# A change to a kernel

A Trainium2 kernel in raw Bass. Each change is traced through the code before it is run; then its result is given, and at the end why.

## The kernel

This version passes the check below. Parts that the changes do not touch are left out, as marked.

~~~python
from contextlib import ExitStack
import concourse.bass as bass
from concourse import mybir
F32 = mybir.dt.float32
F32R = mybir.dt.float32r
BF16 = mybir.dt.bfloat16
I32 = mybir.dt.int32
ALU = mybir.AluOpType
ACT = mybir.ActivationFunctionType
AX = mybir.AxisListType
P = 128
BANK = 512
# ... lines 13 to 15 left out
class Signal:
    def __init__(self, sem, per, credit=0):
        self.sem, self.per, self.credit = sem, per, credit
    def after(self, turn, count):
        return turn * self.per + (self.credit + count)
class Chain:
    def __init__(self, eng, sem, per):
        self.eng, self.sem, self.per = eng, sem, per
        self.turn, self.base, self.count = 0, 0, 0
    def begin(self, turn, base):
# ... lines 26 to 35 left out
def flamingo_block(nc, x, ctx, g_xattn, g_ffn, Wq, Wkv, Wout, router_w, gate_w, up_w, down_w, out):
    B, S, H = x.shape
    L = ctx.shape[2]
    E, _, I = gate_w.shape
    HD = 32
    NH = H // HD
    T = B * S
    KC = H // P
    CB = 4
    NCH = B // CB
    CT = CB * S
    HP = P // HD
    NT = CB * KC
# ... lines 49 to 56 left out
    NJ = 4
# ... lines 58 to 65 stand in the diff
    xf = x.rearrange("b s d -> (b s) d")
# ... lines 67 to 70 left out
    x2_rows = nc.dram_tensor("x2_rows", [T, H], F32, kind="Internal").ap()
# ... lines 72 to 74 left out
    with st:
        def sb(name, shape, dt):
            return st.enter_context(nc.sbuf_tensor(name, shape, dt))
        def sem(name):
            return st.enter_context(nc.semaphore(name))
        ident = sb("ident", [P, P], F32)
        eye = sb("eye", [P, P], BF16)
        mask = sb("mask", [P, S], BF16)
        before = sb("before", [P, S], BF16)
        ones = sb("ones", [P, S], BF16)
        rev_e = sb("rev_e", [P, E], F32)
        tanh_x = sb("tanh_x", [P, 1], F32)
# ... lines 87 to 95 left out
        wo_hi = sb("wo_hi", [P, KC, H], F32R)
        wo_lo = sb("wo_lo", [P, KC, H], F32R)
# ... lines 98 to 108 left out
        qT = sb("qT", [P, KC, CT], F32)
        v = sb("v", [P, CB, NH, HD], F32)
# ... lines 111 to 119 stand in the diff
        x1 = sb("x1", [P, CB, XW], F32)
        x2 = sb("x2", [P, CB, H], F32)
# ... lines 122 to 128 left out
        norm1, norm2 = NormBuffers("norm1"), NormBuffers("norm2")
# ... lines 130 to 147 left out
        u_slot = sb("u_slot", [P, 1], I32)
# ... lines 149 to 157 stand in the diff
        idx_now = sb("idx_now", [P, TT], I32)
# ... lines 159 to 167 left out
        h_f = qT[:, 0:2, 0:CAP]
        wq_raw = raw[:, 0, 0:2, :].rearrange("p a b -> p (a b)").rearrange("p (o i) -> p o i", o=KC)
# ... lines 170 to 176 stand in the diff
                self.batches = slice(first, stop)
                self.scale, self.slot_i, self.tok_i = (b[stop - first < CB] for b in (scales, slots, toks))
# ... lines 179 to 186 left out
                self.rank = self.rank_from[first].rearrange("p (i e) -> p i e", e=E)
# ... lines 188 to 196 stand in the diff
        small_loaded = sem("small_loaded")
# ... lines 198 to 201 left out
        w_turned, w_hi_done, w_lo_done = sem("w_turned"), sem("w_hi_done"), sem("w_lo_done")
# ... lines 203 to 209 left out
        x_lo_done = Signal(sem("x_lo_done"), CB)
        cT_ready = Signal(sem("cT_ready"), 1, 1)
        c_hi_done = Signal(sem("c_hi_done"), 1)
# ... lines 213 to 226 stand in the diff
        ao_hi_done = Signal(sem("ao_hi_done"), CB)
        ao_lo_done = Signal(sem("ao_lo_done"), CB)
        y_ready = Signal(sem("y_ready"), CB, 1)
        x1_done = Signal(sem("x1_done"), CB, 2)
        ln2_ready = Signal(sem("ln2_ready"), 1)
        x2_done = Signal(sem("x2_done"), CB)
# ... lines 233 to 238 left out
        hot_done = Signal(sem("hot_done"), 1)
# ... lines 240 to 246 stand in the diff
        wait_passed, pe_wait_passed = sem("wait_passed"), sem("pe_wait_passed")
# ... lines 248 to 270 left out
        CONSTS = 20
# ... lines 272 to 278 stand in the diff
            sp.dma_start(gates[:, 0:1], g_xattn.rearrange("(a b) -> a b", a=1).to_broadcast([P, 1])).then_inc(small_loaded, 16)
            sp.dma_start(gates[:, 1:2], g_ffn.rearrange("(a b) -> a b", a=1).to_broadcast([P, 1])).then_inc(small_loaded, 16)
            sp.dma_start(router[:], router_w.rearrange("(k p) e -> p k e", p=P)).then_inc(small_loaded, 16)
            sp.dma_start(wkv_raw, Wkv.rearrange("(r p) l -> p r l", p=P)).then_inc(wkv_loaded, 16)
            sp.dma_start(wo_raw, Wout.rearrange("(o p) i -> p o i", p=P)).then_inc(wo_loaded, 16)
            def load_chunk(c):
# ... lines 285 to 287 left out
                sp.dma_start(ctx_t[0:S], ctx_chunk[bass.ds(c, 1)].rearrange("c s i d -> (c s) i d")).then_inc(ctx_loaded.sem, 16)
            def load_residual(c, i):
                sp.wait_ge(x1_done.sem, x1_done.after(c, i - 1))
                sp.dma_start(xr[0:S, i % 2, :], xf[bass.ds(c * CT + i * S, S), :]).then_inc(xr_loaded[i % 2].sem, 16)
# ... lines 292 to 301 stand in the diff
                if load_next:
# ... lines 303 to 340 left out
        def _(pool):
# ... lines 342 to 371 left out
                           allow_small_or_imprecise_dtypes=True).then_inc(consts, 1)
# ... lines 373 to 379 stand in the diff
            def normalise(dst, src, ln, i):
                return nc.gpsimd.tensor_scalar(dst[0:S, i, :], src[0:S, i, 0:H], ln.rstd[0:S, i:i + 1],
                                               ln.shift[0:S, i:i + 1], ALU.mult, ALU.add)
            def normalise_tokens(c, i):
                if i == 0:
                    pool.wait_ge(ln1_ready.sem, ln1_ready.after(c, 1))
                    pool.sem_inc(wait_passed, 1)
                normalise(xn, xt, norm1, i).then_inc(xn_done.sem, 1)
# ... lines 388 to 394 stand in the diff
                pool.wait_ge(slots_done.sem, slots_done.after(c, part.number + 1))
                pool.sem_inc(wait_passed, 1)
# ... lines 397 to 402 left out
            def attend(c, first, last):
# ... lines 404 to 406 left out
                for n in range(NT):
# ... lines 408 to 414 stand in the diff
# ... lines 415 to 420 left out
            for i in range(CB):
# ... lines 422 to 429 stand in the diff
            with pool.Fori(0, NCH - 2) as c:
                attend(c + 1, False, False)
            attend(NCH - 1, False, True)
            pool.wait_ge(tok_scattered.sem, tok_scattered.after(NCH - 1, 0))
# ... lines 434 to 462 left out
            def wait_sent(u):
                pool.wait_ge(rows_sent.sem, rows_sent.after(u, 16 * TT))
                pool.sem_inc(unit_sent.sem, 1)
# ... lines 466 to 472 stand in the diff
# ... lines 473 to 499 left out
        def _(act):
            def copy(dst, src):
                return nc.scalar.activation(dst, src, ACT.Copy)
            for s in (exp_done, silu_done, h_hi_done):
                act.sem_inc(s.sem, s.credit)
            def split_weights(n):
# ... lines 506 to 512 stand in the diff
            def split_context(c, bank=misc_b):
                act.wait_ge(cT_ready.sem, cT_ready.after(c, 1))
# ... lines 515 to 525 stand in the diff
            def keep_values(c, i):
                act.wait_ge(v_ready.sem, v_ready.after(c, i + 1))
                copy(v[0:S, i].rearrange("p h d -> p (h d)"), turn_b[i % 2][0:S, :]).then_inc(v_done.sem, 1)
# ... lines 529 to 535 stand in the diff
                     bank[:, 0:KC * S].rearrange("p (k s) -> p k s", k=KC)).then_inc(x2T_copied.sem, 1)
# ... lines 537 to 572 stand in the diff
# ... lines 573 to 582 left out
            for i in range(CB):
                split_token(0, i, first_token_b[i])
# ... lines 585 to 596 stand in the diff
            attend(NCH - 1, False, True)
# ... lines 598 to 642 left out
        def _(dve):
# ... lines 644 to 646 left out
            def lo_part(dst, src, hi):
                return nc.vector.tensor_tensor(dst, src, hi.bitcast(F32), ALU.subtract)
            def norm_step(ln, part, b=slice(0, CB)):
# ... lines 650 to 675 left out
            NORM_STEPS = 16
            for s in (pT_copied, x1_done, rank_used, h_done, h_lo_done, g_lo_done, rows_done, *w_lo):
                dve.sem_inc(s.sem, s.credit)
            def split_weights(n):
# ... lines 680 to 683 left out
                lo_part(lo, weight_b[n][:], hi).then_inc(w_lo_done, 1)
            def stats(c, i):
                if i == 0:
# ... lines 687 to 693 stand in the diff
            def split_context(c, bank=misc_b):
                dve.wait_ge(c_hi_done.sem, c_hi_done.after(c, 1))
                lo_part(c_lo[:], bank[:, 0:CT], c_hi[:]).then_inc(c_lo_done.sem, 1)
# ... lines 697 to 710 stand in the diff
                hi, lo = (gu_hi[:, s, w], gu_lo[:, s, w]) if w < 2 else (dn_hi[:, s], dn_lo[:, s])
                lo_part(lo, raw[:, s, w, :].rearrange("p (k n) -> p k n", k=KC if w < 2 else JC), hi).then_inc(w_lo[w].sem, 1)
            def choose(c, part, k):
# ... lines 714 to 743 left out
            CHOOSE_STEPS = 10
            def place(c, part, k):
# ... lines 746 to 759 left out
                else:
                    dve.sem_inc(rank_used.sem, 1)
            PLACE_STEPS = 6
# ... lines 763 to 777 stand in the diff
# ... lines 778 to 780 left out
                    dve.sem_inc(ln1_ready.sem, 1)
# ... lines 782 to 834 stand in the diff
                elif not first:
# ... lines 836 to 854 left out
            with dve.Fori(0, NCH - 2) as c:
                chain.begin(c + 1, done)
                attend(c + 1, False, False)
# ... lines 858 to 864 stand in the diff
                    choose(NCH - 1, part0, k - 7)
                norm_step(norm2, k, part1.batches)
            dve.wait_ge(x2_done.sem, x2_done.after(NCH - 1, CB // 2))
# ... lines 868 to 960 left out
        def _(pe):
            def three(dst, a, b, first, last):
                nc.tensor.matmul(dst, a[0], b[0], start=first, stop=False)
                nc.tensor.matmul(dst, a[0], b[1], start=False, stop=False)
                return nc.tensor.matmul(dst, a[1], b[0], start=False, stop=last)
# ... lines 966 to 968 left out
            def turn_weights(n):
# ... lines 970 to 974 left out
                elif n == 9:
                    pe.wait_ge(x_lo_done.sem, x_lo_done.after(0, 1))
                for o in range(4):
                    src = (wq_raw[:, o, n * P:(n + 1) * P] if n < 4 else wkv_raw[:, (n - 4) * 4 + o, :] if n < 6 else
# ... lines 979 to 1011 stand in the diff
                    ins = three(bank, (wkv_hi[:, r], wkv_lo[:, r]), (c_hi[:], c_lo[:]), True, True)
                else:
                    pe.wait_ge(x_lo_done.sem, x_lo_done.after(c, CB))
                    for k in range(KC):
                        ins = three(bank, (wq_hi[:, k, r], wq_lo[:, k, r]), (x_hi[:, k, :], x_lo[:, k, :]), k == 0, k == KC - 1)
                ins.then_inc(kq_ready.sem, 1)
            def values(c, i):
                if i < 2:
                    pe.wait_ge(pT_copied.sem, pT_copied.after(c, 0))
                else:
                    pe.wait_ge(v_done.sem, v_done.after(c, i - 1))
# ... lines 1023 to 1038 stand in the diff
                    pe.wait_ge(v_done.sem, v_done.after(c, CB - 1 + n))
                else:
                    pe.wait_ge(pT_copied.sem, pT_copied.after(c, n - 1))
                for h in range(HP):
                    ins = nc.tensor.transpose(turn_b[n % 2][0:S, h * S:(h + 1) * S], pn[0:S, n % DEEP, h, :], ident[0:S, 0:S])
# ... lines 1044 to 1060 stand in the diff
                pe.wait_ge(x2_done.sem, x2_done.after(c, i + 1))
                if bank is misc_b:
                    if i:
                        pe.wait_ge(x2T_copied.sem, x2T_copied.after(c, i))
                    elif last:
                        pe.wait_ge(rank_used.sem, rank_used.after(c, 0))
                    else:
                        pe.wait_ge(c_lo_done.sem, c_lo_done.after(c + 2, 1))
                for k in range(KC):
                    ins = nc.tensor.transpose(bank[:, k * S:(k + 1) * S], x2[0:S, i, k * P:(k + 1) * P], ident[0:S, 0:S])
                ins.then_inc(x2T_ready.sem, 1)
            def route(c):
                pe.wait_ge(x2T_copied.sem, x2T_copied.after(c, CB))
                for k in range(KC):
                    for i in range(CB):
                        ins = nc.tensor.matmul(whole.logits[i * HD:(i + 1) * HD, :], router_wide[:, k, :],
                                               x2T[:, k, i * S:(i + 1) * S], start=k == 0, stop=k == KC - 1,
                                               tile_position=(0, i * HD), skip_group_check=True)
# ... lines 1079 to 1086 left out
            def turn_logits(c):
                pe.wait_ge(ex_t_done.sem, ex_t_done.after(c, 1))
                pe.sem_inc(pe_wait_passed, 1)
                nc.tensor.transpose(whole.turned, ex_t[:], ident[:]).then_inc(ex_ready.sem, 1)
            def rank(c, part):
                pe.wait_ge(hot_done.sem, hot_done.after(c, part.number + 1))
                nc.tensor.matmul(part.rank_from[part.first], before[0:S, :], hot[0:S, part.batches].rearrange("p i e -> p (i e)"),
                                 start=True, stop=False, skip_group_check=True)
                for i in range(part.first, part.stop - 1):
                    nc.tensor.matmul(part.rank_from[i + 1], ones[0:S, :],
                                     hot[0:S, i:i + 1, :].to_broadcast([S, part.stop - 1 - i, E]), start=False, stop=False,
                                     skip_group_check=True)
                for i in range(part.first, part.stop):
                    ins = nc.tensor.matmul(part.total, ones[0:S, :], hot[0:S, i, :], start=False,
                                           stop=i == part.stop - 1, skip_group_check=True)
                ins.then_inc(rank_ready.sem, 1)
            def find(part):
                pe.wait_ge(in_unit_done, part.number + 1)
                for i in range(part.first, part.stop):
                    for t in range(TT):
                        ins = nc.tensor.matmul(found_b[0:TR, t:t + 1], in_unit[0:S, i, t, :], tok_less[0:S, i:i + 1],
                                               start=i == 0 and t == 0, stop=i == CB - 1, skip_group_check=True)
# ... lines 1109 to 1151 stand in the diff
            for i in range(CB):
# ... lines 1153 to 1155 left out
            for t in range(2 * KC):
                keys_or_queries(0, t)
# ... lines 1158 to 1165 stand in the diff
            attend(NCH - 1, False, True)
            pe.wait_ge(rank_used.sem, rank_used.after(NCH - 1, 0))
# ... lines 1168 to 1251 left out
~~~

## The check

Each version is built for the chip and then run in the instruction-level simulator with its race detector on. The run must end, and the outputs must be finite and agree with the reference within bounds. A version can fail by a data race, a semaphore race, a deadlock, NaN or inf, wrong values, a read of memory that it has not written, or a refusal by the build. The simulator fills memory that was never written with NaN and refuses most reads of bytes that still belong to an earlier tile. The race detector takes semaphore waits and drains, with what follows from them, as order. Queue order serves between TensorE's matmuls and transposes, except in the row-tile case below; on another engine it does not order a compute instruction's write after an earlier compute instruction's read, whatever the distance. It also counts as data races, when nothing orders them, two engines on one PSUM bank and 32-partition quadrant, reads included; two matmuls from different row tiles of one tiling mode into one bank and quadrant; and two Pool instructions in which different Q7 cores both read or both write the same 16 partitions, the cores being counted from each operand's start partition. A wait on an engine's compute instruction covers its earlier compute instructions. Most reads of SBUF or PSUM bytes last written under another tensor's name are refused, padding included.

## Change 1, to the kernel above

~~~diff
--- before.py
+++ after.py
@@ -58,8 +58,6 @@
     JW = I // NJ
     JC = JW // P
     DEEP = 3
-    SOONER = 2
-    SPARE_FROM = 14
     KEEP = HP + 2
     XW = H + 8
     assert L == P and H == KC * P and CB * S <= BANK and JW * KC == JC * H == 1024
@@ -111,9 +109,9 @@
         pr = sb("pr", [P, 2, HP, S], F32)
         pn = sb("pn", [P, DEEP, HP, S], F32)
         pT = sb("pT", [P, KEEP, HP, S], F32)
-        nmx = sb("nmx", [P, DEEP, HP], F32)
-        tot = sb("tot", [P, DEEP, HP], F32)
-        inv = sb("inv", [P, DEEP, HP], F32)
+        nmx = sb("nmx", [P, HP, KC], F32)
+        tot = sb("tot", [P, HP, KC], F32)
+        inv = sb("inv", [P, HP, KC], F32)
         ao_hi = sb("ao_hi", [P, KC, S], F32R)
         ao_lo = sb("ao_lo", [P, KC, S], F32R)
         xr = sb("xr", [P, 2, H], F32)
@@ -149,9 +147,9 @@
         u_count = sb("u_count", [P, 1], F32)
         more_units = sb("more_units", [P, 1], I32)
         units = sb("units", [1, 2 * UNITS_MAX], I32)
-        staging = sb("staging", [P, max(2 * 3 * 1024, KC * CB * HP * S)], F32)
-        raw = staging[:, 0:2 * 3 * 1024].rearrange("p (s w n) -> p s w n", s=2, w=3)
-        keys_b = staging[:, 0:KC * CB * HP * S].rearrange("p (m i j s) -> p m i j s", m=KC, i=CB, j=HP)
+        staging = sb("staging", [P, 2 * 3 * 1024], F32)
+        raw = staging[:].rearrange("p (s w n) -> p s w n", s=2, w=3)
+        kT = staging[:, 2 * 3 * 1024 - KC * CT:].rearrange("p (m t) -> p m t", m=KC)
         gu_hi = sb("gu_hi", [P, 2, 2, KC, JW], F32R)
         gu_lo = sb("gu_lo", [P, 2, 2, KC, JW], F32R)
         idx_next = sb("idx_next", [P, TT], I32)
@@ -170,7 +168,7 @@
         wo_raw = x2[:]
         wkv_raw = raw[:, 0, 2, :].rearrange("p (r l) -> p r l", l=L)
         banks = [st.enter_context(nc.psum_tensor(f"bank{i}", [P, BANK], F32)) for i in range(8)]
-        score_b, turn_b, out_b, misc_b = banks[0:3], banks[3:5], banks[5:7], banks[7]
+        score_b, turn_b, out_b, misc_b = banks[0:4], banks[4:6], banks[6], banks[7]
         class Part:
             def __init__(self, number, first, stop, bank):
                 self.number, self.first, self.stop, self.count = number, first, stop, stop - first
@@ -188,9 +186,8 @@
         whole = Part(0, 0, CB, misc_b)
         last_parts = Part(0, 0, CB // 2, misc_b), Part(1, CB // 2, CB, turn_b[1])
         weight_b = banks[0:6] + banks[4:8]
-        first_token_b, first_context_b = (banks[7], banks[0], banks[2], banks[3]), banks[6]
-        token_b = misc_b, out_b[1], misc_b, out_b[1]
-        last_row_b, found_b = banks[0:4], out_b[0]
+        first_token_b, first_context_b = (banks[7], *banks[1:4]), banks[6]
+        last_row_b, found_b = banks[0:4], turn_b[0]
         in_unit = pT[:].rearrange("p a j s -> p (a j s)")[:, 0:CB * CAP].rearrange("p (i t q) -> p i t q", i=CB, t=TT)
         gate_b, up_b, y_b, xT_b = banks[0:2], banks[2:4], banks[4:6], banks[6:8]
         wq_loaded, wo_loaded, wkv_loaded = sem("wq_loaded"), sem("wo_loaded"), sem("wkv_loaded")
@@ -213,14 +210,13 @@
         c_lo_done = Signal(sem("c_lo_done"), 1)
         kq_ready = Signal(sem("kq_ready"), 2 * KC)
         kq_done = Signal(sem("kq_done"), 2 * KC)
-        keys_zeroed = sem("keys_zeroed")
         v_ready = Signal(sem("v_ready"), CB)
         v_done = Signal(sem("v_done"), CB)
-        s_ready = Signal(sem("s_ready"), NT)
+        s_ready = Signal(sem("s_ready"), CB)
         max_done = Signal(sem("max_done"), NT)
-        exp_done = Signal(sem("exp_done"), NT, DEEP)
+        exp_done = Signal(sem("exp_done"), NT, HP)
         inv_done = Signal(sem("inv_done"), NT)
-        probs = Signal(sem("probs"), NT, DEEP)
+        probs = Signal(sem("probs"), NT, HP)
         pT_ready = Signal(sem("pT_ready"), NT, DEEP)
         pT_copied = Signal(sem("pT_copied"), NT, NT)
         o_ready = Signal(sem("o_ready"), CB, 1)
@@ -240,7 +236,8 @@
         rank_ready = Signal(sem("rank_ready"), 1)
         rank_used = Signal(sem("rank_used"), 1, 2)
         slots_done = Signal(sem("slots_done"), 1)
-        rows_stored = Signal(sem("rows_stored"), 32, 16)
+        x1_stored = Signal(sem("x1_stored"), 16, 16)
+        x2_stored = Signal(sem("x2_stored"), 16, 16)
         tok_scattered = Signal(sem("tok_scattered"), 16 * (CB + 1), 16 * 3)
         dve_chain = sem("dve_chain")
         rows_known = sem("rows_known")
@@ -272,7 +269,8 @@
         block = st.enter_context(nc.Block())
         @block.sync
         def _(sp):
-            sp.sem_inc(rows_stored.sem, rows_stored.credit)
+            sp.sem_inc(x1_stored.sem, x1_stored.credit)
+            sp.sem_inc(x2_stored.sem, x2_stored.credit)
             sp.dma_start(xt[0:S], x_chunk[0]).then_inc(xt_loaded.sem, 16)
             sp.dma_start(ctx_t[0:S], ctx_chunk[0]).then_inc(ctx_loaded.sem, 16)
             sp.dma_start(wq_raw, Wq.rearrange("(o p) i -> p o i", p=P)).then_inc(wq_loaded, 16)
@@ -292,10 +290,10 @@
             def store_x1(c):
                 sp.wait_ge(x1_done.sem, x1_done.after(c, CB))
                 sp.dma_start(x1_rows[bass.ds(c * CT, CT), 0:H].rearrange("(i s) d -> s i d", s=S), x1[0:S, :, 0:H]
-                             ).then_inc(rows_stored.sem, 16)
+                             ).then_inc(x1_stored.sem, 16)
             def store_x2(c):
                 sp.wait_ge(x2_done.sem, x2_done.after(c, CB))
-                sp.dma_start(x2_rows[bass.ds(c * CT, CT), :].rearrange("(i s) d -> s i d", s=S), x2[0:S]).then_inc(rows_stored.sem, 16)
+                sp.dma_start(x2_rows[bass.ds(c * CT, CT), :].rearrange("(i s) d -> s i d", s=S), x2[0:S]).then_inc(x2_stored.sem, 16)
             def rows_of_chunk(c, load_next):
                 for i in range(2, CB):
                     load_residual(c, i)
@@ -373,7 +371,6 @@
             nc.gpsimd.iota(first_rows[:, 0:1], [[0, 1]], base=0, channel_multiplier=1).then_inc(consts, 1)
             nc.gpsimd.iota(first_rows[:, 1:2], [[0, 1]], base=0, channel_multiplier=SLOTS).then_inc(consts, 1)
             pool.wait_ge(consts, CONSTS)
-            nc.gpsimd.memset(staging[:, 3 * 1024:], 0.0).then_inc(keys_zeroed, 1)
             nc.gpsimd.dma_start(token_table.rearrange("(p n) o -> p (n o)", p=P), empty[:]).then_inc(tok_scattered.sem, 16)
             nc.gpsimd.dma_start(unit_table[0:E, :], first_rows[:]).then_inc(tok_scattered.sem, 16)
             nc.gpsimd.dma_start(unit_table[E:UNITS_MAX, :], first_rows[0:UNITS_MAX - E, :]).then_inc(tok_scattered.sem, 16)
@@ -388,7 +385,7 @@
             def normalise_rows(c, i):
                 if i == 0:
                     pool.wait_ge(ln2_ready.sem, ln2_ready.after(c, 1))
-                    pool.wait_ge(rows_stored.sem, rows_stored.after(c, 0))
+                    pool.wait_ge(x2_stored.sem, x2_stored.after(c, 0))
                     pool.sem_inc(wait_passed, 1)
                 normalise(x2, x1, norm2, i).then_inc(x2_done.sem, 1)
             def scatter_tokens(c, part):
@@ -408,7 +405,7 @@
                     pool.wait_ge(inv_done.sem, inv_done.after(c, n + 1))
                     pool.wait_ge(pT_ready.sem, pT_ready.after(c, n + 1 - DEEP))
                     nc.gpsimd.tensor_tensor(pn[0:S, n % DEEP], pr[0:S, n % 2],
-                                            inv[0:S, n % DEEP].unsqueeze(2).to_broadcast([S, HP, S]),
+                                            inv[0:S, n % HP].unsqueeze(2).to_broadcast([S, HP, S]),
                                             ALU.mult).then_inc(probs.sem, 1)
                     if 4 <= n < 4 + CB and not first:
                         normalise_rows(c - 1, n - 4)
@@ -422,8 +419,6 @@
                 normalise_tokens(0, i)
             pool.wait_ge(small_loaded, 48)
             nc.gpsimd.tensor_copy(router_wide[:, :, 0:E], router[:]).then_inc(router_widened, 1)
-            pool.wait_ge(w_turned, 6)
-            nc.gpsimd.memset(staging[:, 0:3 * 1024], 0.0).then_inc(keys_zeroed, 1)
             nc.gpsimd.memset(x1[:], 0.0).then_inc(x1_cleared, 1)
             pool.wait_ge(tok_scattered.sem, tok_scattered.after(0, 0))
             attend(0, True, False)
@@ -466,7 +461,8 @@
             def first_slot(u):
                 return pool.value_load(units[0:1, bass.ds(u * 2 + 1, 1)], min_val=0, max_val=slot_max)
             slot_max = E * SLOTS - CAP
-            pool.wait_ge(rows_stored.sem, rows_stored.after(NCH, 0))
+            pool.wait_ge(x1_stored.sem, x1_stored.after(NCH, 0))
+            pool.wait_ge(x2_stored.sem, x2_stored.after(NCH, 0))
             pool.wait_ge(first_known, 1)
             pool.sem_inc(wait_passed, 1)
             gather_tokens(0)
@@ -506,7 +502,7 @@
                 act.wait_ge(w_turned, n + 1)
                 dst = wq_hi[:, n, :] if n < KC else wkv_hi[:, (n - 4) * 512:(n - 3) * 512] if n < 6 else wo_hi[:, n - 6, :]
                 copy(dst, weight_b[n][:]).then_inc(w_hi_done, 1)
-            def split_token(c, i, bank):
+            def split_token(c, i, bank=misc_b):
                 act.wait_ge(xT_ready.sem, xT_ready.after(c, i + 1))
                 copy(x_hi[:, :, i * S:(i + 1) * S],
                      bank[:, 0:KC * S].rearrange("p (k s) -> p k s", k=KC)).then_inc(x_hi_done.sem, 1)
@@ -515,11 +511,9 @@
                 copy(c_hi[:], bank[:, 0:CT]).then_inc(c_hi_done.sem, 1)
             def keep(c, t):
                 act.wait_ge(kq_ready.sem, kq_ready.after(c, t + 1))
-                m, bank = t // 2, score_b[(NT + t) % DEEP]
+                m, bank = t // 2, score_b[t % HP]
                 if t % 2 == 0:
-                    for j in range(HP):
-                        r = slice(j * HD, (j + 1) * HD)
-                        ins = copy(keys_b[r, m, :, j, :], bank[r, 0:CT].rearrange("p (i s) -> p i s", i=CB))
+                    ins = copy(kT[:, m, :], bank[:, 0:CT])
                 else:
                     ins = nc.scalar.activation(qT[:, m, :], bank[:, 0:CT], ACT.Copy, scale=SCALE)
                 ins.then_inc(kq_done.sem, 1)
@@ -529,7 +523,7 @@
             def split_output(c, i):
                 act.wait_ge(o_ready.sem, o_ready.after(c, i + 1))
                 act.wait_ge(y_ready.sem, y_ready.after(c, i))
-                copy(ao_hi[:], out_b[i % 2][:, 0:KC * S].rearrange("p (k s) -> p k s", k=KC)).then_inc(ao_hi_done.sem, 1)
+                copy(ao_hi[:], out_b[:, 0:KC * S].rearrange("p (k s) -> p k s", k=KC)).then_inc(ao_hi_done.sem, 1)
             def keep_normed(c, i, bank=misc_b):
                 act.wait_ge(x2T_ready.sem, x2T_ready.after(c, i + 1))
                 copy(x2T[:, :, i * S:(i + 1) * S],
@@ -537,36 +531,38 @@
             def exp_logits(c):
                 act.wait_ge(logits_ready.sem, logits_ready.after(c, 1))
                 nc.scalar.activation(ex_t[:], whole.logits, ACT.Exp, scale=-1.0).then_inc(ex_t_done.sem, 1)
+            def exponentials(c, n):
+                act.wait_ge(max_done.sem, max_done.after(c, n + 1))
+                act.wait_ge(probs.sem, probs.after(c, n - 2 + 1))
+                for h in range(KC):
+                    ins = nc.scalar.activation(pr[0:S, n % 2, h, :], score_b[n % HP][0:S, h * S:(h + 1) * S], ACT.Exp,
+                                               bias=nmx[0:S, n % HP, h:h + 1],
+                                               accum_out=tot[0:S, n % HP, h:h + 1])
+                ins.then_inc(exp_done.sem, 1)
             def attend(c, first, last):
-                sooner = SOONER if last else 0
-                for n in range(NT + 1):
-                    if n < NT:
-                        act.wait_ge(max_done.sem, max_done.after(c, n + 1))
-                        act.wait_ge(probs.sem, probs.after(c, n - 2 + 1))
-                        for h in range(HP):
-                            ins = nc.scalar.activation(pr[0:S, n % 2, h, :], score_b[n % DEEP][0:S, h * S:(h + 1) * S], ACT.Exp,
-                                                       bias=nmx[0:S, n % DEEP, h:h + 1],
-                                                       accum_out=tot[0:S, n % DEEP, h:h + 1])
-                        ins.then_inc(exp_done.sem, 1)
-                    if n < CB - 1:
-                        keep_values(c, n + 1)
-                    if n >= 8 and n % HP == 0:
-                        split_output(c, n // HP - 2)
-                    if 2 <= n < 2 + CB and not last:
-                        split_token(c + 1, n - 2, token_b[n - 2])
-                    if n == 2 + CB and not last:
+                for n in range(NT):
+                    i, r = n // HP, n % HP
+                    exponentials(c, n)
+                    if n == 0:
+                        keep_values(c, CB - 1)
+                    if n in (1, 2, 4, 6) and not last:
+                        split_token(c + 1, n // 2 if n != 1 else 0)
+                    if r == 0 and i:
+                        split_output(c, i - 1)
+                    if n == 8 and not last:
                         split_context(c + 1)
-                    if 8 - sooner <= n < 8 - sooner + CB and not first:
-                        keep_normed(c - 1, n - 8 + sooner)
-                    if n == 14 - sooner and not first:
+                    if 8 <= n < 8 + CB and not first:
+                        keep_normed(c - 1, n - 8)
+                    if n == 13 and not first:
                         exp_logits(c - 1)
                 for t in range(2 * KC):
+                    if not last:
+                        keep(c + 1, t)
                     if t == KC:
                         split_output(c, CB - 1)
-                    if not last:
-                        keep(c + 1, t)
                 if not last:
-                    keep_values(c + 1, 0)
+                    for i in range(CB - 1):
+                        keep_values(c + 1, i)
             def split(u, j, w):
                 s = j % 2
                 act.wait_ge(raw_loaded[w][s].sem, raw_loaded[w][s].after(u, 16 * (j // 2 + 1)))
@@ -585,12 +581,12 @@
             act.wait_ge(small_loaded, 48)
             nc.scalar.activation(tanh_x[:], gates[:, 0:1], ACT.Tanh).then_inc(tanh_done, 1)
             nc.scalar.activation(tanh_f[:], gates[:, 1:2], ACT.Tanh).then_inc(tanh_done, 1)
-            act.wait_ge(keys_zeroed, 2)
             for t in range(2 * KC):
                 keep(0, t)
                 if t % 2 == 1:
                     split_weights(6 + t // 2)
-            keep_values(0, 0)
+            for i in range(CB - 1):
+                keep_values(0, i)
             attend(0, True, False)
             with act.Fori(0, NCH - 2) as c:
                 attend(c + 1, False, False)
@@ -687,7 +683,7 @@
                     dve.wait_ge(xt_loaded.sem, xt_loaded.after(c, 16))
                     dve.wait_ge(xn_done.sem, xn_done.after(c, 0))
                 link(nc.vector.bn_stats(norm1.bn[0:S, i, :], xt[0:S, i, :]))
-            def split_token(c, i, bank):
+            def split_token(c, i, bank=misc_b):
                 dve.wait_ge(x_hi_done.sem, x_hi_done.after(c, i + 1))
                 lo_part(x_lo[:, :, i * S:(i + 1) * S], bank[:, 0:KC * S].rearrange("p (k s) -> p k s", k=KC),
                         x_hi[:, :, i * S:(i + 1) * S]).then_inc(x_lo_done.sem, 1)
@@ -697,14 +693,16 @@
             def residual(c, i):
                 dve.wait_ge(y_ready.sem, y_ready.after(c, i + 1))
                 dve.wait_ge(xr_loaded[i % 2].sem, xr_loaded[i % 2].after(c, 16 * (i // 2 + 1)))
-                dve.wait_ge(rows_stored.sem, rows_stored.after(c, 0))
-                nc.vector.scalar_tensor_tensor(out=x1[0:S, i, 0:H], in0=out_b[i % 2][0:S, :], scalar=tanh_x[0:S, 0:1],
+                dve.wait_ge(x1_stored.sem, x1_stored.after(c, 0))
+                if i == 0:
+                    dve.wait_ge(x2_done.sem, x2_done.after(c, 0))
+                nc.vector.scalar_tensor_tensor(out=x1[0:S, i, 0:H], in0=out_b[0:S, :], scalar=tanh_x[0:S, 0:1],
                                                in1=xr[0:S, i % 2, :], op0=ALU.mult, op1=ALU.add).then_inc(x1_done.sem, 1)
                 dve.wait_ge(x1_done.sem, x1_done.after(c, i + 1))
                 link(nc.vector.bn_stats(norm2.bn[0:S, i, :], x1[0:S, i, 0:H]))
             def low_output(c, i):
                 dve.wait_ge(ao_hi_done.sem, ao_hi_done.after(c, i + 1))
-                lo_part(ao_lo[:], out_b[i % 2][:, 0:KC * S].rearrange("p (k s) -> p k s", k=KC), ao_hi[:]).then_inc(ao_lo_done.sem, 1)
+                lo_part(ao_lo[:], out_b[:, 0:KC * S].rearrange("p (k s) -> p k s", k=KC), ao_hi[:]).then_inc(ao_lo_done.sem, 1)
             def split(u, j, w):
                 s = j % 2
                 dve.wait_ge(w_hi[w].sem, w_hi[w].after(u, j + 1))
@@ -763,15 +761,30 @@
             def settled(step, c, part, k):
                 chain.settle()
                 step(c, part, k)
-            def spare(c, k):
-                if k < CHOOSE_STEPS:
-                    settled(choose, c, whole, k)
-            NORM_SPLIT = 4
             def first_rows_norm(c, begin, end):
                 for part in range(begin, end):
                     if part % 2 == 1 and part // 2 < PLACE_STEPS:
                         place(c - 1, whole, part // 2)
                     norm_step(norm2, part, last_parts[0].batches)
+            def row_max(c, n):
+                if n % HP == 0:
+                    dve.wait_ge(s_ready.sem, s_ready.after(c, n // HP + 1))
+                nc.vector.tensor_reduce(nmx[0:S, n % HP], score_b[n % HP][0:S, 0:KC * S].rearrange("p (h s) -> p h s", h=KC),
+                                        AX.X, ALU.max, negate=True).then_inc(max_done.sem, 1)
+            def inverse(c, n):
+                dve.wait_ge(exp_done.sem, exp_done.after(c, n + 1))
+                dve.wait_ge(probs.sem, probs.after(c, n + 1 - HP))
+                nc.vector.reciprocal(inv[0:S, n % HP], tot[0:S, n % HP]).then_inc(inv_done.sem, 1)
+            def keep_turned(c, n):
+                dve.wait_ge(pT_ready.sem, pT_ready.after(c, n + 1))
+                dve.wait_ge(o_ready.sem, o_ready.after(c, (n - KEEP) // HP + 1 if n >= KEEP else 0))
+                nc.vector.tensor_copy(pT[0:S, n % KEEP], turn_b[n % 2][0:S, 0:KC * S].rearrange("p (h s) -> p h s", h=KC)
+                                      ).then_inc(pT_copied.sem, 1)
+            def rows_norm(c, begin, end):
+                for part in range(begin, end):
+                    norm_step(norm2, part)
+                if end == NORM_STEPS:
+                    dve.sem_inc(ln2_ready.sem, 1)
             def attend(c, first, last):
                 if not last:
                     for i in range(CB):
@@ -782,53 +795,59 @@
                 if first:
                     for n in range(6, 10):
                         split_weights(n)
-                if not first:
-                    residual(c - 1, CB - 1)
-                for n in range(NT + 4):
-                    if 2 <= n < NT + 2:
-                        m = n - 2
-                        dve.wait_ge(exp_done.sem, exp_done.after(c, m + 1))
-                        dve.wait_ge(probs.sem, probs.after(c, m + 1 - DEEP))
-                        nc.vector.reciprocal(inv[0:S, m % DEEP], tot[0:S, m % DEEP]).then_inc(inv_done.sem, 1)
-                    if last and n >= SPARE_FROM:
-                        spare(c - 1, 3 * (n - SPARE_FROM))
-                    if n < NT:
-                        b = n % DEEP
-                        dve.wait_ge(s_ready.sem, s_ready.after(c, n + 1))
-                        dve.wait_ge(exp_done.sem, exp_done.after(c, n + 1 - DEEP))
-                        nc.vector.tensor_reduce(nmx[0:S, b], score_b[b][0:S, 0:HP * S].rearrange("p (h s) -> p h s", h=HP),
-                                                AX.X, ALU.max, negate=True).then_inc(max_done.sem, 1)
-                    if last and n >= SPARE_FROM:
-                        spare(c - 1, 3 * (n - SPARE_FROM) + 1)
-                    if 3 <= n < NT + 3:
-                        m = n - 3
-                        dve.wait_ge(pT_ready.sem, pT_ready.after(c, m + 1))
-                        dve.wait_ge(o_ready.sem, o_ready.after(c, (m - KEEP) // HP + 1 if m >= KEEP else 0))
-                        nc.vector.tensor_copy(pT[0:S, m % KEEP], turn_b[m % 2][0:S, 0:HP * S].rearrange("p (h s) -> p h s", h=HP)
-                                              ).then_inc(pT_copied.sem, 1)
-                    if last and n >= SPARE_FROM:
-                        spare(c - 1, 3 * (n - SPARE_FROM) + 2)
-                    if n in (9, 13, 17):
-                        low_output(c, n // HP - 2)
-                    if n == 19 and last:
-                        first_rows_norm(c, 0, NORM_SPLIT)
-                    if n in (12, 17, 19):
-                        residual(c, (n - 11) // HP)
-                    if n < 4 and not first:
-                        for part in range(n * 4, n * 4 + 4):
-                            norm_step(norm2, part)
-                        if n == 3:
-                            dve.sem_inc(ln2_ready.sem, 1)
-                    if 4 <= n < 4 + CB and not last:
-                        split_token(c + 1, n - 4, token_b[n - 4])
-                    if n == 4 + CB and not last:
+                for i in range(CB):
+                    n = HP * i
+                    row_max(c, n)
+                    if i:
+                        keep_turned(c, n - 1)
+                    row_max(c, n + 1)
+                    if i == 1 and not first:
+                        rows_norm(c - 1, 12, NORM_STEPS)
+                    row_max(c, n + 2)
+                    inverse(c, n)
+                    row_max(c, n + 3)
+                    if i == 0 and not first:
+                        residual(c - 1, CB - 1)
+                    if i == 1 and not last:
+                        split_token(c + 1, 2)
+                    if i:
+                        low_output(c, i - 1)
+                    inverse(c, n + 1)
+                    keep_turned(c, n)
+                    if i == 0 and not first:
+                        rows_norm(c - 1, 0, 4)
+                    if i == 0 and not last:
+                        split_token(c + 1, 0)
+                    if i == 2 and not last:
                         split_context(c + 1)
-                    if n == 17 and not first and not last:
-                        for k in range(CHOOSE_STEPS):
+                    inverse(c, n + 2)
+                    keep_turned(c, n + 1)
+                    if i == 0 and not first:
+                        rows_norm(c - 1, 4, 8)
+                    if i < 2 and not last:
+                        split_token(c + 1, 1 + 2 * i)
+                    inverse(c, n + 3)
+                    if i == CB - 1 and last:
+                        residual(c, i - 1)
+                        for k in range(5):
                             settled(choose, c - 1, whole, k)
+                    keep_turned(c, n + 2)
+                    if i == 0 and not first:
+                        rows_norm(c - 1, 8, 12)
+                    if i and not (i == CB - 1 and last):
+                        residual(c, i - 1)
+                if last:
+                    for k in range(5, CHOOSE_STEPS):
+                        settled(choose, c - 1, whole, k)
+                keep_turned(c, NT - 1)
+                if not first and not last:
+                    for k in range(CHOOSE_STEPS):
+                        settled(choose, c - 1, whole, k)
+                if last:
+                    first_rows_norm(c, 0, 4)
                 low_output(c, CB - 1)
                 if last:
-                    first_rows_norm(c, NORM_SPLIT, NORM_STEPS)
+                    first_rows_norm(c, 4, NORM_STEPS)
                     dve.sem_inc(ln2_ready.sem, 1)
                     split(0, 0, 0)
                     residual(c, CB - 1)
@@ -858,7 +877,7 @@
                 assert chain.count == PER_CHUNK, chain.count
             chain.begin(NCH - 1, done)
             attend(NCH - 1, False, True)
-            dve.wait_ge(rows_stored.sem, rows_stored.after(NCH - 1, 0))
+            dve.wait_ge(x2_stored.sem, x2_stored.after(NCH - 1, 0))
             part0, part1 = last_parts
             for k in range(NORM_STEPS):
                 if 7 <= k < 15:
@@ -979,33 +998,31 @@
                            wo_raw[:, o, (n - 6) * P:(n - 5) * P])
                     ins = nc.tensor.transpose(weight_b[n][:, o * P:(o + 1) * P], src, ident[:])
                 ins.then_inc(w_turned, 1)
-            def turn_chunk(c, i, bank, first):
+            def turn_chunk(c, i, bank=misc_b, first=False):
                 pe.wait_ge(xn_done.sem, xn_done.after(c, i + 1))
                 if first:
                     if i:
-                        pe.wait_ge(w_lo_done, i if i == 1 else i + 1)
+                        pe.wait_ge(w_lo_done, i + 1)
                 elif i == 0:
                     pe.wait_ge(rank_used.sem, rank_used.after(c - 2, 0))
-                elif i == 1:
-                    pe.wait_ge(x1_done.sem, x1_done.after(c - 1, 0))
                 else:
-                    pe.wait_ge(x_lo_done.sem, x_lo_done.after(c, i - 1))
+                    pe.wait_ge(x_lo_done.sem, x_lo_done.after(c, i))
                 for k in range(KC):
                     ins = nc.tensor.transpose(bank[:, k * S:(k + 1) * S], xn[0:S, i, k * P:(k + 1) * P], ident[0:S, 0:S])
                 ins.then_inc(xT_ready.sem, 1)
             def turn_context(c, bank=misc_b):
                 pe.wait_ge(ctx_loaded.sem, ctx_loaded.after(c, 16))
                 if bank is misc_b:
-                    pe.wait_ge(x_lo_done.sem, x_lo_done.after(c, CB - 1))
+                    pe.wait_ge(x_lo_done.sem, x_lo_done.after(c, CB))
                 for i in range(CB):
                     ins = nc.tensor.transpose(bank[:, i * S:(i + 1) * S], ctx_t[0:S, i, :], ident[0:S, 0:S])
                 ins.then_inc(cT_ready.sem, 1)
             def keys_or_queries(c, t):
-                m, bank = t // 2, score_b[(NT + t) % DEEP][:, 0:CT]
-                if t < DEEP:
-                    pe.wait_ge(exp_done.sem, exp_done.after(c - 1, NT + t - DEEP + 1))
+                m, bank = t // 2, score_b[t % HP][:, 0:CT]
+                if t < HP:
+                    pe.wait_ge(exp_done.sem, exp_done.after(c - 1, NT + t - HP + 1))
                 else:
-                    pe.wait_ge(kq_done.sem, kq_done.after(c, t - DEEP + 1))
+                    pe.wait_ge(kq_done.sem, kq_done.after(c, t - HP + 1))
                 r = slice(m * P, (m + 1) * P)
                 if t % 2 == 0:
                     pe.wait_ge(c_lo_done.sem, c_lo_done.after(c, 1))
@@ -1023,16 +1040,22 @@
                 r = slice(i * S, (i + 1) * S)
                 three(turn_b[i % 2][0:S, :], (c_hi[:, r], c_lo[:, r]), (wkv_hi[:, H:2 * H], wkv_lo[:, H:2 * H]),
                       True, True).then_inc(v_ready.sem, 1)
-            def scores(c, n):
-                i, m, b = n // KC, n % KC, n % DEEP
+            def mask_scores(c, n):
+                i, r = n // HP, n % HP
                 if n == 0:
                     pe.wait_ge(kq_done.sem, kq_done.after(c, 2 * KC))
-                if n >= DEEP:
-                    pe.wait_ge(exp_done.sem, exp_done.after(c, n - DEEP + 1))
-                nc.tensor.matmul(score_b[b][0:S, 0:HP * S], eye[0:S, 0:S], mask[0:S].unsqueeze(1).to_broadcast([S, HP, S]),
-                                 start=True, stop=False)
-                nc.tensor.matmul(score_b[b][0:S, 0:HP * S], qT[:, m, i * S:(i + 1) * S],
-                                 keys_b[:, m, i].rearrange("p j s -> p (j s)"), start=False, stop=True).then_inc(s_ready.sem, 1)
+                elif i:
+                    pe.wait_ge(exp_done.sem, exp_done.after(c, n - HP + 1))
+                nc.tensor.matmul(score_b[r][0:S, 0:KC * S], eye[0:S, 0:S], mask[0:S].unsqueeze(1).to_broadcast([S, KC, S]),
+                                 start=True, stop=False, skip_group_check=True)
+            def scores(c, i):
+                t = slice(i * S, (i + 1) * S)
+                for m in range(KC):
+                    for r in range(HP):
+                        p = slice(r * HD, (r + 1) * HD)
+                        ins = nc.tensor.matmul(score_b[r][0:S, m * S:(m + 1) * S], qT[p, m, t], kT[p, m, t], start=False,
+                                               stop=m == KC - 1, tile_position=(r * HD, 0), skip_group_check=True)
+                ins.then_inc(s_ready.sem, 1)
             def turn_probs(c, n):
                 pe.wait_ge(probs.sem, probs.after(c, n + 1))
                 if n < 2:
@@ -1044,17 +1067,17 @@
                 ins.then_inc(pT_ready.sem, 1)
             def weigh(c, i):
                 pe.wait_ge(pT_copied.sem, pT_copied.after(c, HP * (i + 1)))
-                pe.wait_ge(x1_done.sem, x1_done.after(c, i - 1))
+                pe.wait_ge(x1_done.sem, x1_done.after(c, i))
                 for m in range(KC):
                     for j in range(HP):
-                        ins = nc.tensor.matmul(out_b[i % 2][j * HD:(j + 1) * HD, m * S:(m + 1) * S], v[0:S, i, m * HP + j, :],
-                                               pT[0:S, (i * KC + m) % KEEP, j, :], start=True, stop=True,
+                        ins = nc.tensor.matmul(out_b[j * HD:(j + 1) * HD, m * S:(m + 1) * S], v[0:S, i, m * HP + j, :],
+                                               pT[0:S, (i * HP + j) % KEEP, m, :], start=True, stop=True,
                                                tile_position=(0, j * HD))
                 ins.then_inc(o_ready.sem, 1)
             def project(c, i):
                 pe.wait_ge(ao_lo_done.sem, ao_lo_done.after(c, i + 1))
                 for k in range(KC):
-                    ins = three(out_b[i % 2][0:S, :], (ao_hi[:, k, :], ao_lo[:, k, :]), (wo_hi[:, k, :], wo_lo[:, k, :]),
+                    ins = three(out_b[0:S, :], (ao_hi[:, k, :], ao_lo[:, k, :]), (wo_hi[:, k, :], wo_lo[:, k, :]),
                                 k == 0, k == KC - 1)
                 ins.then_inc(y_ready.sem, 1)
             def turn_normed(c, i, last, bank=misc_b):
@@ -1109,43 +1132,78 @@
                 if part.stop == CB:
                     ins.then_inc(found, 1)
             def attend(c, first, last):
-                sooner = SOONER if last else 0
-                for n in range(DEEP):
-                    scores(c, n)
-                    if n:
-                        values(c, n)
-                for n in range(NT + 4):
-                    if n + DEEP < NT:
-                        scores(c, n + DEEP)
-                    if n == 0:
-                        values(c, CB - 1)
-                    if n == 1 and first:
-                        pe.wait_ge(w_lo_done, 10)
-                    if 1 <= n < 1 + CB and not last:
-                        turn_chunk(c + 1, n - 1, token_b[n - 1], False)
-                    if n == 1 + CB and not last:
+                for n in range(HP):
+                    mask_scores(c, n)
+                scores(c, 0)
+                if not first:
+                    project(c - 1, CB - 1)
+                values(c, CB - 1)
+                if first:
+                    pe.wait_ge(w_lo_done, 10)
+                if not last:
+                    turn_chunk(c + 1, 0)
+                for i in range(CB):
+                    n = HP * i
+                    if i:
+                        turn_probs(c, n - 1)
+                    if i == 1 and not last:
+                        turn_chunk(c + 1, 2)
+                    if i == 2 and not last:
                         turn_context(c + 1)
-                    if 7 - sooner <= n < 7 - sooner + CB and not first:
-                        turn_normed(c - 1, n - 7 + sooner, last)
-                    if n < NT:
-                        turn_probs(c, n)
-                    if n == 9 and not last:
+                    if i == 2 and not first:
+                        turn_normed(c - 1, 0, last)
+                    if i:
+                        weigh(c, i - 1)
+                    if i == 2 and not first:
+                        turn_normed(c - 1, 1, last)
+                    if i == CB - 1 and not last:
                         pe.wait_ge(x_lo_done.sem, x_lo_done.after(c + 1, CB))
-                    if n >= 5 and n % HP == 1:
-                        weigh(c, n // HP - 1)
-                    if n in (8, 12, 16, 18 if last else 19):
-                        project(c, n // HP - 2 if n < NT + 2 else CB - 1)
-                    if n == 11 - sooner and not first:
+                        keys_or_queries(c + 1, 0)
+                    turn_probs(c, n)
+                    if i < CB - 1:
+                        mask_scores(c, n + 4)
+                    if i == 0 and not last:
+                        turn_chunk(c + 1, 1)
+                    if i == 2 and not first:
+                        turn_normed(c - 1, 2, last)
+                    if i:
+                        project(c, i - 1)
+                    if i == CB - 1 and not first:
                         route(c - 1)
-                    if n == 13 - sooner and not first:
-                        turn_logits(c - 1)
-                    if n == 17 - sooner and not first:
-                        rank(c - 1, whole)
-                    if n >= 13 and not last:
-                        for t in range(n - 13, n - 12) if n < NT + 3 else range(6, 2 * KC):
-                            keys_or_queries(c + 1, t)
+                    if i == CB - 1 and not last:
+                        keys_or_queries(c + 1, 1)
+                    turn_probs(c, n + 1)
+                    if i == 1 and not last:
+                        turn_chunk(c + 1, 3)
+                    if i == 2 and not first:
+                        turn_normed(c - 1, 3, last)
+                    if i < CB - 1:
+                        mask_scores(c, n + 5)
+                    else:
+                        if not last:
+                            keys_or_queries(c + 1, 2)
+                        if not first:
+                            turn_logits(c - 1)
+                    turn_probs(c, n + 2)
+                    if i < CB - 1:
+                        mask_scores(c, n + 6)
+                        mask_scores(c, n + 7)
+                        scores(c, i + 1)
                 if not last:
-                    values(c + 1, 0)
+                    keys_or_queries(c + 1, 3)
+                turn_probs(c, NT - 1)
+                if not last:
+                    keys_or_queries(c + 1, 4)
+                if not first:
+                    rank(c - 1, whole)
+                weigh(c, CB - 1)
+                if not last:
+                    for t in range(5, 2 * KC):
+                        keys_or_queries(c + 1, t)
+                    for i in range(CB - 1):
+                        values(c + 1, i)
+                else:
+                    project(c, CB - 1)
             for n in range(6):
                 turn_weights(n)
             turn_context(0, first_context_b)
@@ -1158,8 +1216,9 @@
                 if t == 0:
                     for n in range(6, 10):
                         turn_weights(n)
-            values(0, 0)
-            pe.wait_ge(w_lo_done, 7)
+            for i in range(CB - 1):
+                pe.wait_ge(w_lo_done, 7 + i % 2)
+                values(0, i)
             attend(0, True, False)
             with pe.Fori(0, NCH - 2) as c:
                 attend(c + 1, False, False)
~~~

### Trace

1. Hunks in order.
- Constants: SOONER and SPARE_FROM go.
- nmx, tot, inv become [P, HP, KC].
- staging shrinks to 6144 columns; keys_b is replaced by kT at its end.
- score_b becomes banks 0-3, turn_b banks 4-5, out_b one bank (6). token_b goes; first_token_b and found_b move.
- keys_zeroed goes. s_ready counts CB per chunk; exp_done and probs get credit HP. rows_stored splits into x1_stored and x2_stored.
- SP: credits and stores follow the split. Pool: memsets go, inv index changes, waits are renamed.
- ACT, DVE and PE: `attend` is rewritten. Scores come from row tiles `tile_position=(r * HD, 0)` after `mask_scores`; all tokens and the context go through misc_b.
- PE prologue: values 0-2 of chunk 0 come before attend.

2. Score layout. H = KC·128 fills one bank, so KC = 4 and HP = 4. `scores` puts head m·HP + r into bank r, columns m·S, from partitions r·32 of qT and kT. `weigh` reads `pT[0:S, (i * HP + j) % KEEP, m, :]` with v head `m * HP + j` and writes rows j·32, columns m·S. The same head meets in each place. The mask matmul has start=True and the score matmuls start=False, so they add to it.

3. Do two row tiles of one mode meet in one bank? Score matmuls of row tile r write only score_b[r]. The mask contracts S rows from partition 0. Its mode equals the 32-row one only if S is 32 or less, and S is not printed. The removed memsets covered both halves of a region sized by KC·CB·HP·S = 64·S, which points to S above 48. This stays a small risk.

4. Credits. exp_done with credit 4: `keys_or_queries(0, t)` waits -16 + 4 + 13 + t = 1 + t, at most 4, so it is met. `inverse(0, 0)` waits 4 + 1 - 4 = 1, met. `exponentials(c, n)` waits for n - 1 normalised tiles, which frees pr slot n % 2. nmx slot r is rewritten only after s_ready of group i, whose masks waited for the exponentials of group i - 1. These hold.

5. pT slots. keep_turned n = 6 needs weigh 0, n = 10 needs weigh 1; slot 4 at n = 10 was last read by group 1. This agrees with (n - 6)//4 + 1.

6. x1 and x2. `residual(c, 0)` now waits `x2_done.after(c, 0)`, that is 4c, so Pool has finished reading x1 of chunk c - 1. x1_stored.after(c, 0) = 16c + 16 needs c stores plus the credit, so the earlier store is finished too. x2 is guarded by x2_stored in normalise_rows. The split loses no order.

7. Prologue banks. Tokens 1 to 3 use banks 1 to 3 after w_lo_done reaches i + 1, which frees weight i's bank. Values use banks 4 and 5, last held by weights 6 and 7, under waits 7 and 8. Sound.

8. attend(0), first=True: no turn_normed runs. PE runs turn_chunk 1, 2, 3 behind x_lo_done; DVE splits token 0 after keep_turned 0, token 1 after keep_turned 1, token 2 before low_output 0, token 3 after keep_turned 5. ACT splits them at n = 1, 2, 4, 6. Each producer precedes its consumer: turn_chunk 2 comes before weigh 0, and low_output 0 comes after split_token 2. This chunk gets through.

9. A middle chunk, c = 1, through group i = 1. PE: turn_probs 3, turn_chunk 2, weigh 0, turn_probs 4, project 0, turn_probs 5, turn_chunk 3, turn_probs 6, scores 2. DVE: max 4, turned 3, the rest of the row norm, max 6, inverse 4, max 7, token 2, low_output 0, inverse 5, turned 4, and on to residual 0. Residual 0 needs Pool's four normalise_rows, after probabilities 4 to 7; inverse 7 and turn 4 are already past. No cycle appears in this group.

10. Group i = 2 of the same chunk. PE order is:
- turn_probs(1, 7)
- `turn_context(c + 1)`, chunk 2
- `turn_normed(c - 1, 0, last)`, chunk 0, last False
- only then `weigh(c, i - 1)`, weigh(1, 1).

In turn_normed the bank is misc_b, i = 0 and last False, so the wait is `c_lo_done.after(c + 2, 1)` with argument c = 0: 2·1 + 0 + 1 = 3. Is the third increment available? The increments are split_context(0) in the prologue, split_context(1) in attend(0) and split_context(2) in attend(1). PE therefore waits for this attend's own split_context.

11. Where does DVE issue it? At i = 2: row_max 8, keep_turned 7, row_max 9, row_max 10, inverse 8, row_max 11, `if i: low_output(c, i - 1)` = low_output(1, 1), inverse 9, keep_turned 8, then `if i == 2 and not last: split_context(c + 1)`. low_output(1, 1) waits ao_hi_done.after(1, 2) = 6, the increment of ACT's split_output(1, 1). That one waits `o_ready.after(c, i + 1)` = 4 + 1 + 2 = 7, which is credit 1, four weighs of chunk 0, weigh(1, 0) and weigh(1, 1). weigh(1, 1) sits behind turn_normed(0, 0) on PE. So PE waits for DVE, DVE for ACT, and ACT for PE. keep_turned 8 would close a second ring, since turn_probs 8 is also behind turn_normed.

12. Could ACT break the ring? At n = 8 ACT runs exponentials 8, then `if r == 0 and i: split_output(c, i - 1)`, and only after it `if n == 8 and not last: split_context(c + 1)`. c_hi_done for chunk 2 thus also stands behind split_output(1, 1). Even with DVE reordered the ring would remain.

13. Did the old order have it? There PE ran turn_normed 0 at n = 7, and DVE split_context at n = 8 came before low_output at n = 9, with ACT's split_context at n = 6. The wait in turn_normed is unchanged while the two splits moved behind output 1.

14. Does the middle body run? `pe.Fori(0, NCH - 2)` covers chunks 1 to NCH - 2; NCH is not printed, but a dynamic loop is there for at least one trip. With two chunks only, the last attend would take the rank_used branch and escape.

15. Weighing. The hold-up in the first middle chunk does not depend on timing: each queue issues in order and three engines wait on one another. The row-tile question is only possible, and the layouts and credits agree. Forecast: the run stops in the middle chunk, with PE at turn_normed, DVE at low_output and ACT at split_output.

Verdict before the run: it deadlocks (chance of passing: 5 in 100).

### Result

The version deadlocked.

~~~text
DeadlockException: Deadlock detected!
simulate(): machine quiescent with 14 timeline(s) still parked — deadlock:
  Core 0: DVE waits for ACT, ACT waits for PE, PE waits for DVE.
  The program has branches, so an instruction said to be still to come may never run.
  Core 0: DVE is stuck at I-2279 (TensorTensor, kernel.py:644): ao_hi_done (Sem135) is 5 and must be >= 6. ACT I-1146 (Activation, kernel.py:498) adds 1 on each pass of its loop, and ACT is stuck in that loop at I-1186; 7 more instructions would add to it.
  Core 0: ACT is stuck at I-1186 (EventSemaphore, just before kernel.py:498): o_ready (Sem134) is 6 and must be >= 7. PE I-3814 (Matmult, kernel.py:1073) adds 1 on each pass of its loop, and PE is stuck in that loop at I-3920; 7 more instructions would add to it.
  Core 0: PE is stuck at I-3920 (Matmult, kernel.py:1093): c_lo_done (Sem122) is 2 and must be >= 3. DVE I-2291 (TensorTensor, kernel.py:644) would add 1, but comes 7 instructions after I-2279, where DVE is st
~~~

## Trying a fix

Steps 10 to 12 found this ring: PE lacks c_lo_done 3 (has 2), DVE ao_hi_done 6 (has 5), ACT o_ready 7 (has 6). The last message line is cut. Both split_context(c + 1) calls must precede output 1 and keep_turned 8, on ACT and DVE alike.

~~~diff
--- before.py
+++ after.py
@@ -548,8 +548,8 @@
                     if n in (1, 2, 4, 6) and not last:
                         split_token(c + 1, n // 2 if n != 1 else 0)
+                    if n == 8 and not last:
+                        split_context(c + 1)
                     if r == 0 and i:
                         split_output(c, i - 1)
-                    if n == 8 and not last:
-                        split_context(c + 1)
                     if 8 <= n < 8 + CB and not first:
                         keep_normed(c - 1, n - 8)
@@ -811,4 +811,6 @@
                     if i == 1 and not last:
                         split_token(c + 1, 2)
+                    if i == 2 and not last:
+                        split_context(c + 1)
                     if i:
                         low_output(c, i - 1)
@@ -819,6 +821,4 @@
                     if i == 0 and not last:
                         split_token(c + 1, 0)
-                    if i == 2 and not last:
-                        split_context(c + 1)
                     inverse(c, n + 2)
                     keep_turned(c, n + 1)
~~~

turn_context is already issued before turn_normed 0, and exponentials 8 needs nothing behind it. Both splits can then finish, PE reaches weigh 1, and keep_normed 0 follows split_output 1. Counts and the DVE chain are unchanged. Following the rest of a middle chunk and the last attend finds no further ring. The risk is a race or wait first reached now, in the later groups or the partly left-out SP and epilogue code. Chance of passing: 73 in 100.

The patched version passed the check.

The pass confirms that moving both context splits forward clears the ring and that no later wait or race stops the run; a chip run of the patched version is not shown. It cures the fault with little added order: output 1's splits now queue behind the context's. "Both split_context(c + 1) calls must precede output 1 and keep_turned 8" overstates: moving `turn_normed` 0, with `turn_normed` 1 after it, behind `turn_probs(c, n)`, and `keep_normed` behind a later exponential, would also open the ring. `keep_turned` is DVE's alone.

## Why change 1 failed

The deciding rule comes from the code and the message: in queues that issue in order, a wait is met only if nothing queued before its increment, on any engine that feeds it, needs an instruction behind the wait. The lines were protected before the change because both splits of the next context came before output 1 on their engines, and DVE's came before any `pT` copy of a tile that PE turned behind the wait. A chip would hang too: the Trainium skill's page "Debugging Trainium Hangs" lists unsatisfiable semaphore waits as a usual cause.

The trace in hindsight. Step 10 decided it by asking which increment meets the wait in `turn_normed`; steps 11 and 12 closed the ring through DVE and ACT, and step 12 showed that reordering DVE alone would not open it.

Step 14 rested on a guess, since NCH is not printed; the message, with engines stuck in their loops, settles that the middle body runs. Reaching it also bears out step 8, that chunk 0 gets through. Step 3's row-tile doubt rested on an unprinted S. The patched version keeps the score lines, and the check raised nothing there. A chip run of them is not shown.

To carry over. When a rewrite reorders per-engine schedules but keeps a wait on another engine's work, follow that wait to the engine that increments it. Check that nothing queued before the increment, on that engine or on any engine that feeds it, needs an instruction behind the wait.
